# A change to a kernel

A Trainium2 kernel in raw Bass. Each change is traced through the code before it is run; then its result is given, and at the end why.

## The inputs

From the reference program:

~~~python
kernel_name = 'mk_recurrent_d1_jaxref_r4_aa4fe6'
_drawn_inputs = setup_inputs
def setup_inputs(seed: int=0):
    np.random.seed(seed)
    _w = jnp.asarray
    def _L0_attn_setup():
        import jax, jax.numpy as jnp
        import numpy as np
        D_MODEL = 512
        N_HEADS = 16
        SEQ_LEN = 512
        BATCH = 2
        BIAS_MAX = 8.0
        def alibi_bias(n_heads, seq_len, dtype):
            pos = jnp.arange(1 - seq_len, 1, dtype=dtype)
            m = jnp.arange(1, n_heads + 1, dtype=dtype) * (BIAS_MAX / n_heads)
            slopes = 1.0 / 2.0 ** m
            return pos[None, :] * slopes[:, None]
        key = jax.random.key(seed)
        k1, k2, k3 = jax.random.split(key, 3)
        s = 1.0 / np.sqrt(D_MODEL)
        x = jax.random.normal(k1, (BATCH, SEQ_LEN, D_MODEL), dtype=jnp.float32)
        Wqkv = jax.random.normal(k2, (3 * D_MODEL, D_MODEL), dtype=jnp.float32) * s
        b_qkv = jnp.zeros((3 * D_MODEL,), dtype=jnp.float32)
        Wout = jax.random.normal(k3, (D_MODEL, D_MODEL), dtype=jnp.float32) * s
        b_out = jnp.zeros((D_MODEL,), dtype=jnp.float32)
        return {'x': x, 'Wqkv': Wqkv, 'b_qkv': b_qkv, 'Wout': Wout, 'b_out': b_out}
    _L0_attn_in = _L0_attn_setup()
    def _L0_ffn_setup():
        import jax, jax.numpy as jnp
        import numpy as np
        DIM = 512
        HIDDEN = 2048
        NUM_EXPERTS = 2
        BATCH, SEQ = (4, 256)
        key = jax.random.key(seed)
        k1, k2, k3, k4 = jax.random.split(key, 4)
        x = jax.random.normal(k1, (BATCH, SEQ, DIM), dtype=jnp.float32)
        w_router = jax.random.normal(k2, (NUM_EXPERTS, DIM), dtype=jnp.float32) * (1.0 / np.sqrt(DIM))
        w_fc = jax.random.normal(k3, (NUM_EXPERTS, HIDDEN, DIM), dtype=jnp.float32) * (1.0 / np.sqrt(DIM))
        w_proj = jax.random.normal(k4, (NUM_EXPERTS, DIM, HIDDEN), dtype=jnp.float32) * (1.0 / np.sqrt(HIDDEN))
        return {'x': x, 'w_router': w_router, 'w_fc': w_fc, 'w_proj': w_proj}
    _L0_ffn_in = _L0_ffn_setup()
    _d = {'L0_attn_x': _L0_attn_in['x'], 'L0_attn_Wqkv': _L0_attn_in['Wqkv'], 'L0_attn_b_qkv': _L0_attn_in['b_qkv'], 'L0_attn_Wout': _L0_attn_in['Wout'], 'L0_attn_b_out': _L0_attn_in['b_out'], 'L0_ffn_w_router': _L0_ffn_in['w_router'], 'L0_ffn_w_fc': _L0_ffn_in['w_fc'], 'L0_ffn_w_proj': _L0_ffn_in['w_proj']}
    _x0 = _d['L0_attn_x']
    _d['L0_attn_x'] = jax.random.normal(jax.random.fold_in(jax.random.key(seed), 1), (8, 512, 512), dtype=_x0.dtype)
    del _x0
    return _d
def setup_inputs(seed=0):
    import zlib
    import numpy as np
    out = dict(_drawn_inputs(seed))
    spreads = {'L0_attn_b_qkv': (0.0, 0.1), 'L0_attn_b_out': (0.0, 0.1)}
    factors = {}
    for name, (base, spread) in spreads.items():
        noise = np.random.default_rng([zlib.crc32(name.encode()), seed]).standard_normal(out[name].shape)
        drawn = base * np.exp(spread * noise) if base else spread * noise
        out[name] = jnp.asarray(drawn.astype(out[name].dtype))
    for name, factor in factors.items():
        out[name] = (out[name] * factor).astype(out[name].dtype)
    return out
~~~

## The kernel

This version passes the check below. Parts that the changes do not touch are left out, as marked.

~~~python
import concourse.bass as bass
from concourse import mybir
from concourse.alu_op_type import AluOpType as ALU
from contextlib import ExitStack
import numpy as np
P = 128
B, S, D = 8, 512, 512
H, HD = 16, 32
TOK = B * S
KC = D // P
QB = S // P
HG = P // HD
# ... lines 13 to 27 left out
AX = mybir.AxisListType
RMAX = bass.bass_isa.ReduceOp.max
C_ID, C_LT, C_BASE, C_F, C_TOK, C_NSL, C_SLOT = 0, 128, 256, 768, 772, 776, 792
C_N = C_SLOT + SLOTS
(X_SWQ, X_RPM, X_SWO, X_SWR, X_PA, X_PM, X_PAO, X_PAR, X_CK, X_CC, X_CS, X_CR, X_T0, X_T1,
 X_S1, X_S2, X_CY, X_PA1, X_PA2, X_N) = range(20)
def constants():
    c = np.zeros((P, C_N), np.float32)
    p = np.arange(P)
    c[:, C_ID:C_ID + P] = np.eye(P)
    c[:, C_LT:C_LT + P] = p[:, None] < p[None, :]
    k = np.arange(S)
    c[:, C_BASE:C_BASE + S] = k[None, :] - (S - 1)
    c[:, C_BASE + S - P:C_BASE + S] += np.where(p[None, :] > p[:, None], MASK, 0.0)
    slope = 2.0 ** (-(np.arange(H) + 1) * 8.0 / H)
    for g in range(NG):
        c[:, C_F + g] = (HD ** -0.5) / slope[g * HG + p // HD]
    for i in range(QB):
        c[:, C_TOK + i] = i * P + p
    c[:, C_NSL:C_NSL + H] = -slope[None, :]
    c[:, C_SLOT:C_SLOT + SLOTS] = TT * np.arange(SLOTS)[None, :] + P
    return c
def wait(eng, sem, value, apart=None):
    if isinstance(value, int) and value <= 0:
        return
    eng.wait_ge(sem, value)
    if apart is not None and not isinstance(value, int):
        eng.sem_inc(apart, 1)
def within(n, lo, hi):
    return not isinstance(n, int) or lo <= n < hi
# ... lines 58 to 64 stand in the diff
        ("o", -1, 0), ("x", 1, 0), ("ctx", 0, 0), ("o", -1, 1), ("x", 1, 1),
        ("x", 1, 2), ("o", -1, 2), ("o", -1, 3), ("x", 1, 3),
        ("q", 1, 0), ("ctx", 0, 1), ("logits", 1, 0), ("k", 1, 0), ("q", 1, 1),
        ("k", 1, 1), ("v", 1, 0), ("ctx", 0, 2), ("rank", 1, 0), ("v", 1, 1),
        ("v", 1, 2), ("v", 1, 3)]
STEP = [(0, 1), (2,), (3,), (4,), (5, 6, 7), (8, 9), (10, 11), (12, 13),
        (14, 15), (16, 17), (18,), (19,), (20, 21), (23, 22), (24,), (25,)]
WMAX_AT = (5, 8, 12, 14)
WMAX_LAST = (2, 4, 9, 11)
ROUTE_AT = (1, 3, 5, 6)
# ... lines 75 to 80 stand in the diff
    return (b, n) if 0 <= n < H else ((b + 1, n - H) if n >= H else (b - 1, n + H))
def attention_block(nc, ctx, io, sc, conf, esum, mall, eslot, eint, tint, ebase):
    with ExitStack() as mem:
        sb = lambda n, s, d: mem.enter_context(nc.sbuf_tensor(n, s, d))
        wqkv = sb("wqkv", [P, KC, 2, 3 * D], F16)
        pt = sb("pt", [P, 2, HG, CAUSAL], F32)
        pr = sb("pr", [P, HG, CAUSAL], F32)
        v = sb("v", [P, 2, QB, D], F32)
        qs = sb("qs", [P, 2, HG, S], F16)
        ks = sb("ks", [P, 2, HG, S], F16)
        cx = sb("cx", [P, NG, 2, S], F16)
        bout = sb("bout", [P, D], F32)
        cf = sb("cf", [P, S], F32)
        xin = sb("xin", [P, QB, D], F32)
        xn = sb("xn", [P, QB, D], F32)
        xT = sb("xT", [P, 2, 2, KC, S], F16)
        stage = sb("stage", [P, 2, S], F32)
        pre = sb("pre", [P, 2, 2, S], F16)
        base = sb("base", [P, S], F32)
        so = sb("so", [P, QB, D], F32)
        wst = sb("wst", [P, 2048], F32)
        wout = sb("wout", [P, NG, 2, D], F16)
        wr = sb("wr", [P, KC, 2, E], F16)
        wr_f = sb("wr_f", [P, KC * E], F32)
        bqk = sb("bqk", [P, 3 * NG], F32)
        bqs = sb("bqs", [P, 3 * NG], F32)
        cq = sb("cq", [P, NG], F32)
        nsl = sb("nsl", [P, H], F32)
        lt16 = sb("lt16", [P, P], F16)
        ones16 = sb("ones16", [P, P], F16)
# ... lines 111 to 133 left out
        ex = sb("ex", [P, QB], F32)
        e16 = sb("e16", [P, QB + 1], F16)
        epre = sb("epre", [P, QB + 1], F16)
        ef = sb("ef", [P, QB + 1], F32)
        rk = sb("rk", [P, QB + 1], F32)
        t0 = sb("t0", [P, QB], F32)
        t1 = sb("t1", [P, QB], F32)
        pos = sb("pos", [P, QB], I32)
        meta = sb("meta", [P, QB, MROW], F32)
        psA = [mem.enter_context(nc.psum_tensor(f"psA{i}", [P, 512], F32)) for i in range(ABANKS)]
        psS = [mem.enter_context(nc.psum_tensor(f"psS{i}", [P, 512], F32)) for i in range(3)]
        psT = [mem.enter_context(nc.psum_tensor(f"psT{i}", [P, 512], F32)) for i in range(3)]
    rows = [psS[0][:, 0:P], psS[0][:, P:3 * P], psS[1][:, 0:3 * P], psS[2][:, 0:4 * P]]
    sem = lambda n: ctx.enter_context(nc.semaphore(n))
    names = ("const_in w_in wr_in bout_in largest absmax nmr_ready am_turned am_row am_spread scales biases w_split_hi w_split_lo setup "
             "ln_stats rstd_ready xn_ready xT_done xT_hi xT_lo V_done V_out "
             "qk_done qk_staged qk_hi qk_lo S_done ttr_done exp_done rden_done norm_done "
             "T_done T_act T_dve PV_done ctx_staged ctx_hi ctx_lo O_done O_evac "
             "R_done R_part R2_done logits_read rank_read e_ready nd_ready rexp_done meta_ready m_in wmax_in wmax_done "
             "apart_dve apart_sp apart_pool dve_link wm_link pool_link meta_out routed scaled "
             "fam_turned fam_row fam_spread").split()
    s = {n: sem(n) for n in names}
    x_in = [sem(f"x_in{i}") for i in range(QB)]
    s_out = [sem(f"s_out{i}") for i in range(QB)]
    wq_in = [sem(f"wq_in{i}") for i in range(KC)]
    stored = [sem("q_stored"), sem("k_stored")]
    stacked = [[sem(f"{n}_stacked{p}") for p in range(2)] for n in "qk"]
    wflat = pt[:, :, :, :].rearrange("p a h n -> p (a h n)")
    wq_f = wflat[:, 0:KC * 3 * D]
    wo_f = so
# ... lines 164 to 170 stand in the diff
            else:
                yield dst[0][:, :, w, c], dst[1][:, :, w, c], src[:, :, w, c], X_SWQ
        for g in range(NG):
            yield wout[:, g, 0, :], wout[:, g, 1, :], wo_f[:, g, :], X_SWO
    def job_count(b, p):
        kind, db, i = JOBS[p]
        if kind in ("logits", "rank"):
            return s[kind + "_read"], b + db + 1
        n = (b + db) * QB + i
        if kind == "ctx":
            return s["ctx_staged"], n + 1
        if kind in ("q", "k"):
            return s["qk_staged"], n * 2 + 1 + (kind == "k")
        return s[{"o": "O_evac", "x": "xT_lo", "v": "V_out"}[kind]], n + 1
    def first_rows(b, p):
# ... lines 186 to 192 stand in the diff
    def att_sync(sp, ffn):
        for i in range(QB):
            sp.sem_inc(s_out[i], 16)
        for i in range(QB):
            sp.dma_start(xin[:, i, :], io["x"][i * P:(i + 1) * P, :]).then_inc(x_in[i], 16)
            if i == 1:
                sp.dma_start(conf[:], io["const"]).then_inc(s["const_in"], 16)
        sp.dma_start(wr_f[:], io["wr"]).then_inc(s["wr_in"], 16)
        sp.dma_start(bqk[:], io["bqkv"]).then_inc(s["wr_in"], 16)
        for kc in range(KC):
            c = kc * 3 * D
            sp.dma_start(wq_f[:, c:c + 3 * D], io["wqkv"][:, c:c + 3 * D]).then_inc(wq_in[kc], 16)
        sp.dma_start(wo_f[:].rearrange("p g n -> p (g n)"), io["wout"]).then_inc(s["w_in"], 16)
        sp.dma_start(bout[:], io["bout"]).then_inc(s["bout_in"], 16)
        def stack(b, g):
            u = b * NG + g
            if not within(u, 0, NU):
                return
            par = g % 2
            for w, dst, parts in ((0, qs, (0, 1, 0, 1)), (1, ks, (0, 0, 1, 1))):
                wait(sp, s["qk_hi"], u * 2 + 1 + w, s["apart_sp"])
                wait(sp, s["qk_lo"], u * 2 + 1 + w, s["apart_sp"])
                wait(sp, stacked[w][par], (b * 2 + g // 2) * 64, s["apart_sp"])
                sp.dma_start(io["qk"][w, par].rearrange("a p n -> p a n"),
                             pre[:, w, :, :]).then_inc(stored[w], 16)
                wait(sp, stored[w], (u + 1) * 16, s["apart_sp"])
                wait(sp, s["S_done"], (u - 1) * 16, s["apart_sp"])
                for r in range(4):
                    sp.dma_start(dst[r * HD:(r + 1) * HD, par, :, :],
                                 io["qk"][w, par, parts[r]].rearrange("(j d) n -> d j n", j=HG)
                                 ).then_inc(stacked[w][par], 16)
        def iteration(b, odd):
# ... lines 225 to 261 left out
    def att_tensor(pe, ffn):
        def bank(b, p):
# ... lines 264 to 266 left out
            while True:
# ... lines 268 to 271 left out
                if job_exists(bb, q):
                    if JOBS[p] != ("q", 1, 0) or JOBS[q][0] != "x":
# ... lines 274 to 284 left out
        def job(b, odd, p, mid):
            kind, db, i = JOBS[p]
            batch, par = b + db, (odd + db) % 2
            if b == -1 and JOBS[p] in SPLIT_FOR:
                pe.wait_ge(s["w_split_lo"], SPLIT_FOR[JOBS[p]])
            if b == 0 and JOBS[p] in (("q", 0, 2), ("k", 0, 2)):
                pe.wait_ge(s["w_split_lo"], 7 + (kind == "k"))
            if b == 1 and (kind, i) == ("o", 0):
                pe.wait_ge(s["w_split_lo"], NSPLIT)
# ... lines 294 to 314 left out
            elif kind == "logits":
# ... lines 316 to 353 left out
            if r == 0:
                wait(pe, s["norm_done"], (h + 1) * QB)
            ps = psT[r]
            if r < 2:
                wait(pe, s["T_act"], h * 2 + r - 1)
            else:
                wait(pe, s["T_dve"], h)
            kbs = TJOBS[r]
            for kb in kbs:
                for i in range(kb, QB):
                    o = SEG[kb] - SEG[kbs[0]] + (i - kb) * P
                    c = ROWOFF[i] + kb * P
                    last = nc.tensor.transpose(ps[:, o:o + P], pr[:, j, c:c + P],
                                               conf[:, C_ID:C_ID + P])
            last.then_inc(s["T_done"], 1)
        def pv(b, g, par, psC):
            u = b * NG + g
            wait(pe, s["T_act"], (u + 1) * 8)
            wait(pe, s["T_dve"], (u + 1) * 4)
            if g == 0:
                wait(pe, s["V_out"], (b + 1) * QB)
            for kb in range(QB):
                w = S - kb * P
                for j in range(HG):
                    c = (g * HG + j) * HD
                    last = nc.tensor.matmul(
                        psC[j * HD:(j + 1) * HD, kb * P:S], v[:, par, kb, c:c + HD],
                        pt[:, g % 2, j, SEG[kb]:SEG[kb] + w], start=(kb == 0), stop=(kb == QB - 1))
            last.then_inc(s["PV_done"], 1)
        def iteration(b, odd):
# ... lines 384 to 390 stand in the diff
                    between()
                for n, p in enumerate(todo):
                    job(b, odd, p, between if n == 0 else lambda: None)
                ptrans(b, g, j, 2)
                if b == -1 and step == 7:
                    turn_maxima(slice(0, 4), 1)
                    spread_maxima(4, 1)
                if b == -1 and step == 10:
                    turn_maxima(slice(2, 3), 2)
                if b == -1 and step == 12:
                    spread_maxima(1, 2)
# ... lines 402 to 407 stand in the diff
                        pv(b + db, JOBS[p][2], (odd + db) % 2, bank(b, p))
                if b == B - 1 and step == 12:
                    pe.wait_ge(s["wm_link"], 4 * B)
                    pe.wait_ge(s["O_evac"], (B - 1) * QB)
                    nc.tensor.transpose(psA[0][0:2, 0:P], fam[:, 0:2], conf[:, C_ID:C_ID + P]).then_inc(s["fam_turned"], 1)
                if b == B - 1 and step == 13:
                    pe.wait_ge(s["fam_row"], 1)
                    nc.tensor.matmul(psA[0][:, 0:2], ones4[0:2, :], famd[:], start=True, stop=True
                                     ).then_inc(s["fam_spread"], 1)
                if (b, step) in ((B - 1, 14), (B, 0)):
                    ffn["xtrans"](pe, 0, int(b == B))
        def turn_maxima(cols, n):
            pe.wait_ge(s["absmax"], n)
            nc.tensor.transpose(psT[2][0:cols.stop - cols.start, 0:P], am[:, cols], conf[:, C_ID:C_ID + P]
                                ).then_inc(s["am_turned"], 1)
        def spread_maxima(k, n):
            pe.wait_ge(s["am_row"], n)
            nc.tensor.matmul(psT[2][:, 0:k], ones4[0:k, :], amd[0:k, 0:k], start=True, stop=True
                             ).then_inc(s["am_spread"], 1)
        pe.sem_inc(s["O_done"], 1)
        pe.wait_ge(s["const_in"], 16)
        batches(pe, iteration)
        ffn["tensor"](pe)
    def att_scalar(act, ffn):
# ... lines 432 to 438 stand in the diff
                act.wait_ge(s["biases"], 1)
        def read_out(kind, b, i, par, ps):
            if kind in ("q", "k"):
                w, n = int(kind == "k"), (b * NG + i) * 2
                wait(act, s["qk_done"], n + 1 + w)
                wait(act, s["qk_lo"], n - 1 + w)
                nc.scalar.activation(stage[:, w, :], ps[:], ACT.Identity,
                                     bias=bqs[:, w * NG + i:w * NG + i + 1],
                                     scale=cq[:, i:i + 1] if w == 0 else sc[:, X_CK:X_CK + 1]
                                     ).then_inc(s["qk_staged"], 1)
            elif kind == "ctx":
                u = b * NG + i
                wait(act, s["PV_done"], u + 1)
                wait(act, s["ctx_lo"], u)
                nc.scalar.activation(cf[:], ps[:], ACT.Identity, bias=bqs[:, 2 * NG + i:2 * NG + i + 1],
                                     scale=sc[:, X_CC:X_CC + 1]).then_inc(s["ctx_staged"], 1)
            elif kind == "x":
                if i == 0:
                    wait(act, s["V_done"], (b - 1) * QB)
                    wait(act, s["qk_done"], (b - 1) * 2 * NG)
                    wait(act, s["R_done"], b - 1)
                wait(act, s["xT_done"], b * QB + i + 1)
                nc.scalar.activation(xT[:, par, 0, :, i * P:(i + 1) * P],
                                     ps[:].rearrange("p (k n) -> p k n", k=KC),
                                     ACT.Copy, scale=1024.0).then_inc(s["xT_hi"], 1)
            elif kind == "v":
                wait(act, s["V_done"], b * QB + i + 1)
                if i == 0:
                    wait(act, s["PV_done"], (b - 1) * NG)
                nc.scalar.activation(v[:, par, i, :], ps[:], ACT.Copy,
                                     scale=2.0 ** -19).then_inc(s["V_out"], 1)
        def iteration(b, odd):
            more = within(b, -1, B - 1)
            for step in range(H):
                g, j = step // HG, step % HG
                if b == -1 and step in (8, 10, 12):
                    prepare(*{8: (0, 6), 10: (6, 7), 12: (7, 8)}[step])
                hd = b * H + step
                hb, h = head_at(b, step + E_LEAD)
                def turned(r):
                    if not within(b, 0, B):
                        return
                    kbs = TJOBS[r]
                    w = sum(S - kb * P for kb in kbs)
                    o = SEG[kbs[0]]
                    if r == 0 and j == 0:
                        wait(act, s["PV_done"], b * NG + g - 1)
                    wait(act, s["T_done"], hd * 3 + r + 1)
                    nc.scalar.activation(pt[:, g % 2, j, o:o + w], psT[r][:, 0:w], ACT.Copy
                                         ).then_inc(s["T_act"], 1)
                def exps(i):
                    if not within(hb, 0, B):
                        return
                    c = (h % HG) * QB + i
                    if i == 0:
                        wait(act, s["rden_done"], hb * H + h - HG + 1)
                    wait(act, s["ttr_done"], (hb * H + h) * QB + i + 1)
                    p_ = pr[:, h % HG, ROWOFF[i]:ROWOFF[i] + (i + 1) * P]
                    nc.scalar.activation(p_, p_, ACT.Exp, bias=mn[:, c:c + 1], scale=-1.0,
                                         accum_out=den[:, c:c + 1]).then_inc(s["exp_done"], 1)
                if j == (1 if b < B else 0):
                    for args in jobs(b, odd, step // HG * HG, ("ctx",)):
                        read_out(*args)
                turned(0)
                exps(0)
                exps(1)
                turned(1)
                exps(2)
                for args in jobs(b, odd, step):
                    read_out(*args)
                exps(3)
                if (b, step) == (B - 1, 15):
                    ffn["turn_hi"](act, 0, 0, 0)
                    ffn["split_hi"](act, range(0, 1))
                if (b, step) == (B, 0):
                    ffn["split_hi"](act, range(1, 3))
                    ffn["turn_hi"](act, 0, 1, 0)
                    ffn["split_hi"](act, range(3, 6))
                if b == -1 and 3 <= step < 6:
                    for i in {3: (0, 1), 4: (2,), 5: (3,)}[step]:
                        act.wait_ge(s["nmr_ready"], 1)
                        nc.scalar.activation(xn[:, i, :], xin[:, i, :], ACT.Identity, bias=nmr[:, i:i + 1],
                                             scale=rstd[:, 0, i:i + 1]).then_inc(s["xn_ready"], 1)
                if b == 0 and step in (8, 12):
                    prepare(step // 2 + 4, step // 2 + 6)
                if more and step == 12:
                    wait(act, s["nd_ready"], b + 2)
                    nc.scalar.activation(ex[:], nd[:], ACT.Exp).then_inc(s["rexp_done"], 1)
        batches(act, iteration)
        ffn["scalar"](act)
    def att_vector(dve, ffn):
        n_setup = [0]
        def setup(ins):
            n_setup[0] += 1
            ins.then_inc(s["setup"], 1)
# ... lines 534 to 549 left out
            def largest(c, src, *arrived):
                for sm, value in arrived:
                    dve.wait_ge(sm, value)
                nc.vector.tensor_reduce(am[:, c:c + 1], src, AX.X, ALU.max, apply_absolute_value=True)
            if step == 3:
                largest(1, bqk[:, :], (s["wr_in"], 32))
                largest(3, wr_f[:, :])
            for kc in {2: (0,), 1: (1,), 3: (2,), 4: (3,)}.get(step, ()):
                largest(4 + kc, wq_f[:, kc * 3 * D:(kc + 1) * 3 * D], (wq_in[kc], 16))
            if step == 4:
                nc.vector.memset(t1[:], 0.0).then_inc(s["largest"], 1)
                dve.wait_ge(s["largest"], 1)
                nc.vector.tensor_reduce(am[:, 0:1], am[:, 4:4 + KC], AX.X, ALU.max).then_inc(s["absmax"], 1)
        def low_parts(first, last):
            for n in range(first, last):
                hi, lo, src, c = list(weight_parts())[n]
                dve.wait_ge(s["w_split_hi"], n + 1)
                nc.vector.scalar_tensor_tensor(out=lo, in0=src, scalar=x(c), in1=hi, op0=ALU.mult,
                                               op1=ALU.subtract).then_inc(s["w_split_lo"], 1)
        def prepare(step):
            if step == 5:
                dve.wait_ge(s["const_in"], 16)
                dve.wait_ge(s["am_turned"], 1)
                setup(nc.vector.tensor_reduce(amx[:, 0:1], psT[2][0:4, 0:P], AX.X, ALU.max))
                ts(amd[:], conf[0:4, C_ID:C_ID + 4], amx[:, 0:1], None, ALU.mult).then_inc(s["am_row"], 1)
            if step == 6:
                dve.wait_ge(s["am_spread"], 1)
                setup(ts(amr[:, 0:4], psT[2][:, 0:4], 1e-9, None, ALU.max))
                pow2(x(X_PA), amr[:, 0:1])
                setup(nc.vector.reciprocal(x(X_SWQ), x(X_PA)))
# ... lines 580 to 586 stand in the diff
                ts(x(X_RPM, 3), x(X_RPM, 3), 2.0 ** 14, None, ALU.mult).then_inc(s["scales"], 1)
                dve.wait_ge(s["scales"], 2)
                setup(ts(x(X_T1), x(X_RPM), x(X_PA), None, ALU.mult))
                ts(x(X_CK), x(X_T1), 2.0 ** -24, None, ALU.mult)
                ts(x(X_CC), x(X_T1), 2.0 ** -20, None, ALU.mult)
                ts(x(X_CR), x(X_PAR), 2.0 ** -24, None, ALU.mult)
                ts(bqs[:], bqk[:], x(X_RPM), None, ALU.mult)
                setup(ts(cq[:], conf[:, C_F:C_F + NG], x(X_T1), None, ALU.mult))
# ... lines 595 to 607 stand in the diff
                setup(ts(base[:], conf[:, C_BASE:C_BASE + S], x(X_T0), None, ALU.mult))
            if step == 11:
                dve.wait_ge(s["am_turned"], 2)
                nc.vector.tensor_reduce(amd[0:1, 0:1], psT[2][0:1, 0:P], AX.X, ALU.max).then_inc(s["am_row"], 1)
                low_parts(6, 7)
# ... lines 613 to 625 stand in the diff
            if step == 12:
                low_parts(10, 12)
        def route(part):
            LAST = SLOTS - 1
            if part == 0:
                setup(ts(n0[:, 0:1], esum[:, 0:1], -1.0, float(TOK), ALU.mult, ALU.add))
                setup(ts(n0[:, 0:1], n0[:, 0:1], float(TOK - 1), None, ALU.min))
                setup(nc.vector.tensor_copy(n0i[:, 0:1], n0[:, 0:1]))
                setup(ts(n0i[:, 1:2], n0i[:, 0:1], P, None, ALU.bitwise_and))
            if part == 1:
                setup(ts(n0i[:, 0:1], n0i[:, 0:1], TOK - P, None, ALU.bitwise_and))
                setup(nc.vector.tensor_copy(n0[:, 1:3], n0i[:]))
                setup(ts(eslot[:], conf[:, C_SLOT:C_SLOT + SLOTS], n0[:, 0:1], None, ALU.is_gt))
                setup(ts(eslot[:, LAST:SLOTS], n0[:, 2:3], 1.0 / P, None, ALU.mult))
            if part == 2:
                setup(ts(n0[:, 3:4], n0[:, 1:2], -1.0, float(TOK - P), ALU.mult, ALU.add))
                setup(ts(tf[:], eslot[:], n0[:, 2:3], -1.0, ALU.mult, ALU.mult))
                setup(nc.vector.tensor_tensor(tf[:], tf[:], conf[:, C_SLOT:C_SLOT + SLOTS], ALU.add))
                setup(ts(tint[:], tf[:], 1.0 / P, -1.0, ALU.mult, ALU.add))
            if part == 3:
                setup(ts(tf[:, 0:1], eslot[:, LAST:SLOTS], n0[:, 3:4], n0[:, 1:2], ALU.mult, ALU.add))
                setup(ts(tint[:, LAST:SLOTS], tf[:, 0:1], 1.0 / P, None, ALU.mult))
                setup(ts(eint[:], eslot[:], eslot[:, 0:1], None, ALU.not_equal))
                setup(ts(ebase[:, 0:1], eslot[:, 0:1], 2.0 * HC, None, ALU.mult))
                ts(ebase[:, 1:2], eslot[:, 0:1], -2.0 * HC, 2.0 * HC, ALU.mult, ALU.add).then_inc(s["routed"], 1)
                dve.wait_ge(s["routed"], 1)
        def weight_row():
            dve.wait_ge(s["fam_turned"], 1)
            setup(nc.vector.tensor_reduce(fam[0:2, 3:4], psA[0][0:2, 0:P], AX.X, ALU.max))
            setup(ts(fam[0:2, 3:4], fam[0:2, 3:4], 1e-9, None, ALU.max))
# ... lines 656 to 665 left out
        def iteration(b, odd):
            nxt, par = b + 1, 1 - odd
# ... lines 668 to 677 left out
            def context_high(pb, pg):
                if within(pb, 0, B):
                    wait(dve, s["ctx_staged"], pb * NG + pg + 1)
                    wait(dve, s["O_done"], pb * QB + 1)
                    nc.vector.tensor_copy(cx[:, pg, 0, :], cf[:]).then_inc(s["ctx_hi"], 1)
            def last_low():
                dve.wait_ge(s["ctx_hi"], NU)
                nc.vector.tensor_tensor(cx[:, NG - 1, 1, :], cf[:], cx[:, NG - 1, 0, :],
                                        ALU.subtract).then_inc(s["ctx_lo"], 1)
            def ln_apply(i):
                if i == 0:
                    wait(dve, s["rstd_ready"], nxt + 1)
                wait(dve, s["xT_done"], b * QB + i + 1)
                nc.vector.tensor_scalar(xn[:, i, :], xin[:, i, :], mv[:, i, 0:1], rstd[:, par, i:i + 1],
                                        ALU.subtract, ALU.mult).then_inc(s["xn_ready"], 1)
            def read_out(kind, bj, i, pj, ps):
                if kind == "x":
                    wait(dve, s["xT_hi"], bj * QB + i + 1)
                    nc.vector.scalar_tensor_tensor(
                        out=xT[:, pj, 1, :, i * P:(i + 1) * P],
                        in0=ps[:].rearrange("p (k n) -> p k n", k=KC), scalar=1024.0,
                        in1=xT[:, pj, 0, :, i * P:(i + 1) * P], op0=ALU.mult, op1=ALU.subtract
                    ).then_inc(s["xT_lo"], 1)
                elif kind == "o":
                    wait(dve, s["O_done"], bj * QB + i + 2)
                    wait(dve, s_out[i], (bj + 1) * 16)
                    nc.vector.scalar_tensor_tensor(
                        out=so[:, i, :], in0=ps[:], scalar=x(X_CS),
                        in1=bout[:], op0=ALU.mult, op1=ALU.add).then_inc(s["O_evac"], 1)
                elif kind == "logits":
# ... lines 708 to 716 stand in the diff
                    w, n = int(kind == "k"), (bj * NG + i) * 2
                    wait(dve, s["qk_staged"], n + 1 + w)
                    wait(dve, stored[w], (bj * NG + i) * 16)
                    nc.vector.tensor_copy(pre[:, w, 0, :], stage[:, w, :]).then_inc(s["qk_hi"], 1)
            def choose(psR):
                wait(dve, s["R_done"], nxt + 1)
                wait(dve, s["R2_done"], nxt)
                ts(lg[:].rearrange("p i e -> p (i e)"), psR, x(X_CR), None, ALU.mult
                   ).then_inc(s["logits_read"], 1)
                if b >= 0:
                    choose_rest()
            def choose_rest():
                dve.wait_ge(s["logits_read"], nxt + 1)
                link(nc.vector.tensor_tensor(dl[:], lg[:, :, 1], lg[:, :, 0], ALU.subtract))
                nc.vector.scalar_tensor_tensor(out=nd[:], in0=dl[:], scalar=-1.0, in1=dl[:],
                                               op0=ALU.mult, op1=ALU.min).then_inc(s["nd_ready"], 1)
                link(ts(ef[:, 0:QB], dl[:], 0.0, None, ALU.is_gt))
                nc.vector.tensor_copy(e16[:, 0:QB], ef[:, 0:QB])
                link(nc.vector.tensor_copy(epre[:, 1:2], ef[:, 0:1]))
                for i in range(1, QB):
                    link(nc.vector.tensor_tensor(epre[:, i + 1:i + 2], epre[:, i:i + 1], ef[:, i:i + 1],
                                                 ALU.add))
                nc.vector.memset(t0[:, 0:1], 0.0).then_inc(s["e_ready"], 1)
            def place(psK):
                wait(dve, s["R2_done"], nxt + 1)
                wait(dve, s["rexp_done"], nxt + 1)
# ... lines 743 to 748 stand in the diff
                link(ts(t1[:], tid[:], -1.0, float(TOK - 1), ALU.mult, ALU.add))
                link(nc.vector.tensor_tensor(t1[:], t1[:], ef[:, 0:QB], ALU.mult))
                link(nc.vector.tensor_tensor(t0[:], t0[:], t1[:], ALU.add))
                nc.vector.tensor_copy(pos[:], t0[:])
                nc.vector.tensor_copy(meta[:, :, 0], tid[:])
                link(ts(t1[:], ex[:], 1.0, None, ALU.add))
                nc.vector.tensor_copy(meta[:, :, 2], ef[:, 0:QB])
                nc.vector.tensor_copy(meta[:, :, 3], mv[:, :, 0])
                nc.vector.tensor_copy(meta[:, :, 4], rstd[:, par, :])
                link(nc.vector.reciprocal(meta[:, :, 1], t1[:]))
                link(ts(tid[:], tid[:], float(S), None, ALU.add))
                nc.vector.memset(rk[:, 0:1], 0.0).then_inc(s["meta_ready"], 1)
            for step in range(H):
                g, j = step // HG, step % HG
                if b == -1:
                    if step != 1:
                        magnitudes(step)
                    prepare(step)
                    if step == 2:
                        dve.wait_ge(s["rstd_ready"], 1)
                        nc.vector.scalar_tensor_tensor(out=nmr[:], in0=mv[:, :, 0], scalar=-1.0, in1=rstd[:, par, :],
                                                       op0=ALU.mult, op1=ALU.mult).then_inc(s["nmr_ready"], 1)
                        magnitudes(1)
                hd = b * H + step
                hb, h = head_at(b, step + M_LEAD)
                def turned(r):
                    if not within(b, 0, B):
                        return
                    kbs = TJOBS[r]
                    w = sum(S - kb * P for kb in kbs)
# ... lines 779 to 787 left out
                    if i == 0:
                        wait(dve, s["T_done"], (hb * H + h - HG + 1) * 3)
                    w = (i + 1) * P
                    c = (h % HG) * QB + i
                    wait(dve, s["S_done"], (hb * H + h) * QB + max(i, 1) + 1, s["apart_dve"])
                    nc.vector.tensor_tensor_reduce(
                        out=pr[:, h % HG, ROWOFF[i]:ROWOFF[i] + w], in0=rows[i],
                        in1=base[:, S - w:S], scale=nsl[:, h:h + 1], scalar=3e38,
                        op0=ALU.add, op1=ALU.min, accum_out=mn[:, c:c + 1]).then_inc(s["ttr_done"], 1)
                rb, rh = head_at(b, step + N_LEAD)
                if within(rb, 0, B):
                    wait(dve, s["exp_done"], (rb * H + rh + 1) * QB)
                    wait(dve, s["norm_done"], (rb * H + rh - HG + 1) * QB)
                    c = (rh % HG) * QB
                    nc.vector.reciprocal(rden[:, c:c + QB], den[:, c:c + QB]).then_inc(s["rden_done"], 1)
                masked(0)
                masked(1)
                masked(2)
                masked(3)
                if step == (1 if b < B else 0):
                    context_high(b - 1, NG - 1)
                    if b == B:
                        last_low()
                if more and step < 2:
                    ln_stats(2 * step)
                    ln_stats(2 * step + 1)
                for args in jobs(b, odd, step, ("q", "k", "x", "o", "logits", "rank")):
                    read_out(*args)
                turned(2)
                if b == -1 and step != 9:
# ... lines 818 to 823 stand in the diff
                    ln_apply(step - 3)
                at = WMAX_AT if b < B - 1 else WMAX_LAST
                if within(b, 0, B) and step in at:
                    m = at.index(step)
                    c, lo = m // 2, m % 2 * (2048 // 2)
                    wait(dve, s["wmax_in"], (b * 2 + c + 1) * 16)
                    nc.vector.tensor_reduce(fam[:, 2:3], wst[:, lo:lo + 2048 // 2], AX.X, ALU.max,
                                            apply_absolute_value=True).then_inc(s["wmax_done"], 1)
                    dve.wait_ge(s["wmax_done"], b * 4 + m + 1)
                    nc.vector.tensor_tensor(fam[:, c:c + 1], fam[:, c:c + 1], fam[:, 2:3], ALU.max
                                            ).then_inc(s["wm_link"], 1)
                    dve.wait_ge(s["wm_link"], b * 4 + m + 1)
                if g and j == 3:
                    context_high(b, g - 1)
                if b == B - 1 and step in ROUTE_AT:
                    route(ROUTE_AT.index(step))
                if b == B - 1 and step in (8, 10):
                    dve.wait_ge(s["m_in"], 16)
                    ffn["fetch"](dve, step // 2 - 4, step // 2 - 4)
                if b == B - 1 and step == 13:
                    weight_row()
                    ffn["norm"](dve, 0, 0, 0)
                if b == B - 1 and step == 14:
                    weight_scales()
                if b == B - 1 and step == 15:
                    ffn["norm"](dve, 0, 1, 0)
                    ffn["turn_lo"](dve, 0, 0, 0)
                    ffn["split_lo"](dve, range(0, 1))
                if b == B and step in (0, 4, 5, 6):
                    ffn["split_lo"](dve, (range(1, 3), range(3, 4), range(4, 5), range(5, 6))[max(0, step - 3)])
# ... lines 854 to 858 left out
    def att_gpsimd(pool, ffn):
# ... lines 860 to 864 left out
        def iteration(b, odd):
            nxt, par = b + 1, 1 - odd
            more = within(b, -1, B - 1)
            for step in range(H):
# ... lines 869 to 887 left out
                for kind, bj, i, _, _ in jobs(b, odd, step, ("q", "k")):
# ... lines 889 to 922 left out
def ffn_block(nc, ctx, io, sc, conf, mall, eslot, eint, tint, ebase, rec, gidx, att, s_out, stored):
    sb = lambda n, s, d: ctx.enter_context(nc.sbuf_tensor(n, s, d))
    sem = lambda n: ctx.enter_context(nc.semaphore(n))
    bank = lambda n: ctx.enter_context(nc.psum_tensor(n, [P, 512], F32))
# ... lines 927 to 1272 left out
def build(nc, x, wqkv, bqkv, wout, bout, wr, wf, const, out):
# ... lines 1274 to 1278 left out
    with ExitStack() as ctx:
        sc = ctx.enter_context(nc.sbuf_tensor("sc", [P, X_N], F32))
        conf = ctx.enter_context(nc.sbuf_tensor("conf", [P, C_N], F32))
        esum = ctx.enter_context(nc.sbuf_tensor("esum", [P, 1], F32))
        mall = ctx.enter_context(nc.sbuf_tensor("mall", [P, TOK // P, MROW], F32))
        eslot = ctx.enter_context(nc.sbuf_tensor("eslot", [P, SLOTS], F32))
        eint = ctx.enter_context(nc.sbuf_tensor("eint", [P, SLOTS], I32))
        tint = ctx.enter_context(nc.sbuf_tensor("tint", [P, SLOTS], I32))
        ebase = ctx.enter_context(nc.sbuf_tensor("ebase", [P, E], I32))
        rec = ctx.enter_context(nc.sbuf_tensor("rec", [P, 4, TT // P * MROW], F32))
        gidx = ctx.enter_context(nc.sbuf_tensor("gidx", [P, 4, TT // P], I32))
        att, s_out, stored, programs = attention_block(nc, ctx, io, sc, conf, esum, mall, eslot, eint, tint, ebase)
        ffn = ffn_block(nc, ctx, io, sc, conf, mall, eslot, eint, tint, ebase, rec, gidx, att, s_out, stored)
        att_sync, att_tensor, att_scalar, att_vector, att_gpsimd = programs
        block = ctx.enter_context(nc.Block(no_gpsimd_drain=True))
# ... lines 1294 to 1334 left out
~~~

## The check

Each version is built for the chip and then run in the instruction-level simulator with its race detector on. The run must end, and the outputs must be finite and agree with the reference within bounds. A version can fail by a data race, a semaphore race, a deadlock, NaN or inf, wrong values, a read of memory that it has not written, or a refusal by the build. The simulator fills memory that was never written with NaN and refuses most reads of bytes that still belong to an earlier tile.

## Change 1, to the kernel above

~~~diff
--- before.py
+++ after.py
@@ -58,7 +58,7 @@
 def batches(eng, iteration):
     for b in range(-1, B + 1):
         iteration(b, b % 2)
-SPLIT_FOR = {("q", 1, 0): 1, ("logits", 1, 0): 2, ("k", 1, 0): 3, ("q", 1, 1): 4, ("k", 1, 1): 5,
+SPLIT_FOR = {("q", 1, 0): 1, ("logits", 1, 0): 3, ("k", 1, 0): 2, ("q", 1, 1): 4, ("k", 1, 1): 5,
              ("v", 1, 0): 6}
 NSPLIT = 12
 JOBS = [("q", 0, 2), ("ctx", -1, 3), ("k", 0, 2), ("q", 0, 3), ("k", 0, 3),
@@ -75,6 +75,8 @@
 NJOB = len(JOBS)
 ABANKS = 2
 S_LEAD, M_LEAD, E_LEAD, N_LEAD = 4, 3, 2, 1
+def step_jobs(b, step):
+    return STEP[step][::-1] if (b, step) == (-1, 9) else STEP[step]
 def job_exists(b, pos):
     return not isinstance(b, int) or 0 <= b + JOBS[pos][1] < B
 def head_at(b, n):
@@ -164,7 +166,7 @@
     def weight_parts():
         src = wq_f.rearrange("p (k w n) -> p k w n", k=KC, w=3)
         dst = [wqkv[:, :, a, :].rearrange("p k (w n) -> p k w n", w=3) for a in range(2)]
-        for w, c in ((0, slice(0, P)), (None, None), (1, slice(0, P)), (0, slice(P, 2 * P)), (1, slice(P, 2 * P)),
+        for w, c in ((0, slice(0, P)), (1, slice(0, P)), (None, None), (0, slice(P, 2 * P)), (1, slice(P, 2 * P)),
                      (2, slice(0, D)), (0, slice(2 * P, D)), (1, slice(2 * P, D))):
             if w is None:
                 yield wr[:, :, 0, :], wr[:, :, 1, :], wr_f[:].rearrange("p (k n) -> p k n", n=E), X_SWR
@@ -186,7 +188,7 @@
         kind, _, i = JOBS[p]
         return psT[i - 2] if b == -1 and kind == "x" and i >= 2 else None
     def jobs(b, odd, step, kinds=("q", "k", "v", "x", "o", "logits", "rank")):
-        for p in STEP[step]:
+        for p in step_jobs(b, step):
             kind, db, i = JOBS[p]
             if job_exists(b, p) and kind in kinds:
                 yield kind, b + db, i, (odd + db) % 2, first_rows(b, p) or psA[p % ABANKS]
@@ -384,7 +386,9 @@
             for step in range(H):
                 g, j = step // HG, step % HG
                 ptrans(b, g, j, 0)
-                todo = [p for p in STEP[step] if job_exists(b, p) and JOBS[p][0] != "ctx"]
+                todo = [p for p in step_jobs(b, step) if job_exists(b, p) and JOBS[p][0] != "ctx"]
+                late = [p for p in todo if b == 0 and JOBS[p][0] == "x"]
+                todo = [p for p in todo if p not in late]
                 def between():
                     ptrans(b, g, j, 1)
                 if not todo:
@@ -402,6 +406,8 @@
                 hb, h = head_at(b, step + S_LEAD)
                 if within(hb, 0, B):
                     scores(hb, h)
+                for p in late:
+                    job(b, odd, p, lambda: None)
                 for p in STEP[step]:
                     if JOBS[p][0] == "ctx" and job_exists(b, p):
                         db = JOBS[p][1]
@@ -432,7 +438,7 @@
         def prepare(first, last):
             act.wait_ge(s["scales"], 3 if first >= 8 else 1)
             for n, (hi, _, src, c) in list(enumerate(weight_parts()))[first:last]:
-                if n == 1:
+                if n == 2:
                     act.wait_ge(s["scales"], 2)
                 nc.scalar.activation(hi, src, ACT.Copy, scale=sc[:, c:c + 1]).then_inc(s["w_split_hi"], 1)
             if first == 0:
@@ -580,7 +586,7 @@
                 ts(x(X_SWQ), x(X_SWQ), 2.0 ** 14, None, ALU.mult).then_inc(s["scales"], 1)
                 dve.wait_ge(s["scales"], 1)
             if step == 8:
-                low_parts(0, 1)
+                low_parts(0, 2)
                 setup(ts(amr[:, 1:2], amr[:, 0:1], float(D), amr[:, 1:2], ALU.mult, ALU.add))
                 pow2(x(X_PM, 3), amr[:, 1:4])
                 setup(nc.vector.reciprocal(x(X_RPM, 3), x(X_PM, 3)))
@@ -595,13 +601,12 @@
                 ts(cq[:], cq[:], 2.0 ** -30, None, ALU.mult)
                 setup(nc.vector.tensor_tensor(bqs[:, 0:NG], bqs[:, 0:NG], conf[:, C_F:C_F + NG], ALU.mult))
                 ts(bqs[:, 0:NG], bqs[:, 0:NG], 2.0 ** -6, None, ALU.mult).then_inc(s["biases"], 1)
-                low_parts(1, 5)
+                low_parts(2, 5)
                 nc.vector.tensor_copy(lt16[:], conf[:, C_LT:C_LT + P])
                 setup(nc.vector.tensor_copy(tid[:], conf[:, C_TOK:C_TOK + QB]))
         def prepare_late(step):
-            if step == 8:
+            if step == 9:
                 low_parts(5, 6)
-            if step == 9:
                 setup(ts(x(X_T0), x(X_PM), x(X_PM), 2.0 ** -22, ALU.mult, ALU.mult))
                 setup(ts(nsl[:], conf[:, C_NSL:C_NSL + H], x(X_T0), None, ALU.mult))
                 setup(nc.vector.reciprocal(x(X_T0), x(X_T0)))
@@ -613,13 +618,14 @@
             if step == 13:
                 dve.wait_ge(s["am_spread"], 2)
                 setup(ts(amr[:, 2:3], psT[2][:, 0:1], 1e-9, None, ALU.max))
+            if step == 15:
+                low_parts(7, 8)
                 pow2(x(X_PAO), amr[:, 2:3])
                 setup(nc.vector.reciprocal(x(X_SWO), x(X_PAO)))
                 ts(x(X_SWO), x(X_SWO), 2.0 ** 14, None, ALU.mult).then_inc(s["scales"], 1)
                 dve.wait_ge(s["scales"], 3)
                 setup(ts(x(X_CS), x(X_PM), x(X_PAO), 2.0 ** -28, ALU.mult, ALU.mult))
                 dve.wait_ge(s["bout_in"], 16)
-                low_parts(7, 8)
         def out_weights(step):
             if step == 8:
                 low_parts(8, 10)
@@ -708,9 +714,9 @@
                     choose(ps[:, 0:QB * E])
                     if b == -1:
                         dve.wait_ge(s["w_in"], 16)
+                        prepare_late(9)
                         nc.vector.tensor_reduce(am[:, 2:3], wo_f[:].rearrange("p g n -> p (g n)"), AX.X, ALU.max,
                                                 apply_absolute_value=True).then_inc(s["absmax"], 1)
-                        prepare_late(9)
                 elif kind == "rank":
                     place(ps[:, 0:QB + 1])
                 else:
@@ -743,6 +749,9 @@
                 wait(dve, s["meta_out"], nxt * QB * 16)
                 nc.vector.tensor_scalar(rk[:], psK, esum[:, 0:1], None, ALU.add
                                         ).then_inc(s["rank_read"], 1)
+                if b >= 0:
+                    place_rest()
+            def place_rest():
                 dve.wait_ge(s["rank_read"], nxt + 1)
                 nc.vector.tensor_copy(esum[:, 0:1], rk[:, QB:QB + 1])
                 link(nc.vector.tensor_tensor(t0[:], tid[:], rk[:, 0:QB], ALU.subtract))
@@ -818,6 +827,8 @@
                     prepare_late(step)
                     if step == 10:
                         choose_rest()
+                    if step == 15:
+                        place_rest()
                 if b == 0:
                     out_weights(step)
                 if more and b >= 0 and 3 <= step < 7:
~~~

### Trace

1. Hunks, in order.
 - `SPLIT_FOR`: k(0) needs 2, logits needs 3.
 - `step_jobs`: reverses `STEP[9]` = (16,17) for b = -1.
 - `weight_parts`: k(0:P) becomes part 1 and wr part 2.
 - `jobs` and the tensor engine's `todo`: use `step_jobs`. x jobs of b = 0 become `late`, after `scores`.
 - Scalar `prepare`: the `scales` 2 wait moves to n == 2.
 - Vector `prepare(8)`: `low_parts(0, 2)`, later `low_parts(2, 5)`.
 - `prepare_late`: part 5 moves from step 8 to 9, and part 7 plus the X_PAO/X_SWO/X_CS work from 13 to 15.
 - Logits read-out: `prepare_late(9)` goes ahead of the `wo_f` maximum.
 - `place` splits; for b = -1, `place_rest` runs at step 15.

2. Part numbering. The parts are 0 q0, 1 k0, 2 wr, 3 q1, 4 k1, 5 v, 6 q rest, 7 k rest, 8..11 out. `SPLIT_FOR` asks 1 for q0, 2 for k0, 3 for logits, 4 and 5 for q1 and k1, 6 for v. Each equals the part index plus one. The b = 0 wait `7 + (kind == "k")` gives 7 for part 6 and 8 for part 7. The counts agree.

3. Can the scale waits cycle? Scalar step 8 runs `prepare(0, 6)`: `scales` >= 1, parts 0 and 1 with X_SWQ, then `scales` >= 2, then parts 2 to 5. Vector raises `scales` to 1, runs `low_parts(0, 2)` on `w_split_hi` 1 and 2, then raises `scales` to 2. Both high parts precede the second wait. X_SWR is first used at part 2, after that wait. Vector raises `biases` before `low_parts(2, 5)`. No cycle.

4. k ahead of logits at b = -1, step 9. Job 17 uses `psA[1]` and job 16 uses `psA[0]`, so the swap shares no bank. Tensor, scalar and vector take the same `step_jobs` order. Vector's k read-out waits `qk_staged`, which scalar raises after the k matmuls, before any need for `logits_read`. Job 18 (`psA[0]`) comes in step 10, after both. This closes.

5. Part 5 inside `prepare_late(9)`. It waits `w_split_hi` 6, which scalar reaches in step 8. The v job in step 12 waits 6. `base` and `nsl` are written at step 9, and the first `masked` use is `head_at(-1, 13 + 3)` = (0, 0) at step 13. `absmax` 2 comes later on vector, and tensor waits for it at step 10 before vector's step 11 wait on `am_turned` 2. No cycle.

6. Late x jobs, b = 0, steps 4..7. Step 4: o(-1,0) does not exist, so `todo` is empty and `between()` runs directly; `scores(0, 8)` follows, then x(1,0) in `psA[0]`, then the ctx job in `psA[1]`. Scalar's `xT_hi` and vector's `xT_lo` wait on that x job. Do the scores need anything after those read-outs? Vector calls `masked` for head 7 ahead of its `read_out` loop, and scalar's `exps(0..2)` also come earlier. Step 5: x(1,1) reuses `psA[1]` after ctx; scalar reads ctx at j == 1 before its x read-out. Tensor's bank bookkeeping is partly left out, but position order in each bank is unchanged. No printed cycle.

7. Deferred scale work. `amr[:, 2:3]` is still taken from `psT[2]` at step 13, so that bank is released as early as before. X_SWO is first used by scalar `prepare(8, 10)` at b = 0, step 8, behind `scales` 3. X_CS is first used by an o read-out of b = 1. Vector reaches `scales` 3 at step 15 of b = -1. This holds.

8. `place_rest` at step 15. `rk` was copied from PSUM at step 13, and `rank_read` frees the bank there. `ex` is next written at b = 0, step 12, behind `nd_ready` 2. `ef`, `mv` and `tid` are next rewritten by vector itself later. `meta` and `meta_ready` arrive later; the GpSimd wait on them is left out.

9. Part 7 at step 15: what storage does it read? `wflat = pt[...]` and `wq_f = wflat[:, 0:KC * 3 * D]`, so the source is inside `pt`. Part 7 is w = 1, n = 256..511: flat columns k*1536 + 768 .. k*1536 + 1023. For k = 0 that is 768..1023. `CAUSAL` must hold 128*(4+3+2+1) = 1280 columns, so this lies in `pt[:, 0, 0, :]`, the region of head 0 of batch 0.

10. Who overwrites it? At b = 0, step 0, scalar's `turned(0)` and `turned(1)` write `pt[:, 0, 0, o:o + w]`. With key blocks of 512, 384, 256 and 128 columns laid out in order, kb = 1 occupies 512..895 and covers 768..895. `SEG` and `TJOBS` are left out. A group holding both kb 1 and kb 2 would need 640 columns, more than one 512-column bank. In the natural layout the vector engine therefore cannot own all of 768..1023, and scalar writes part of it.

11. Is the vector read ordered before that write? Scalar waits `T_done`; tensor's transposes wait `norm_done` of head 0; that follows `rden_done` of head 0. At b = -1, step 15, `head_at(-1, 16)` = (0, 0), so `rden_done` is raised near the top of the step. `masked(0..3)`, the read-outs, and only then `prepare_late(15)` with `low_parts(7, 8)` come after. The chain that releases scalar begins ahead of part 7's read. In the old position, step 13, part 7 preceded `rden_done` on vector.

12. Do other waits restore the order? Tensor's q(0,2) job waits `w_split_lo` 7, meaning part 6 only; its r = 1 transposes are issued as `mid` of that job. The wait for 8 is in k(0,2) at step 1, after head 0 is transposed. Scalar's `exps` for head 2 wait `ttr_done`, raised by `masked` earlier in vector step 15. `PV_done` at u = 0 is skipped. `w_split_hi` comes from scalar itself. The Trainium skill's overview page says engines run in parallel and meet only through semaphores, so vector's program order alone does not hold scalar.

13. One possible rescue is GpSimd waiting `meta_ready` before normalising head 0: `meta_ready` is raised after part 7. Those GpSimd lines are left out, so no printed line supplies that order.

14. Weighing. The renumbering, reordered k, late x and deferred rank all close. The exposed place is part 7 reading staging columns in `pt` after `rden_done` has released scalar's overwrite of head 0. A detector would meet it as an unordered vector read against a scalar write; the wrong weights that might follow would come later. The forecast is a data race, with unseen GpSimd order and `TJOBS` as the doubt.

Verdict before the run: it fails with a data race (chance of passing: 36 in 100).

### Result

The version failed with a data race.

~~~text
RaceCondition: Single-core race (core 0)
WRITE(pt) without proper synchronization with prior op READ(pt) which is DVE instruction #107, but this WRITE is only synchronized with DVE instructions through #106.
Prior Instruction I-32324 : DVE TensorScalarPtr wait:S[w_split_hi]>=8 out=[dt.float16@wqkv_set+2304:[[12288, 128], [3072, 4], [1, 256]]] in=[dt.float32@pt_set+768:[[10240, 128], [1536, 4], [1, 256]], dt.float32@sc_set:[[19, 128], [1, 1]], dt.float16@wqkv_set+768:[[12288, 128], [3072, 4], [1, 256]]] op0=AluOpType.mult reverse0=False op1=AluOpType.subtract reverse1=False apply_transpose=False is_tensor_scalar_addr=False is_scalar_tensor_tensor=True is_tensor_tensor_scan=False negate_second_output=False  update:S[w_split_lo]++1
Current Instruction I-29007 : ACT Activation wait:S[T_done]>=2 out=[dt.float32@pt_set+512:[[10240, 128], [1, 512]]] in=[dt.float32@psT1_set:[[512, 128], [1, 512]], 0, 1, 0] func=ActivationFunctionType.Copy  update:S[T_act]++1
~~~

## Trying a fix

Steps 9 to 12 found this: the `pt_set+768` read waiting `w_split_hi` >= 8 is `low_parts(7, 8)` at step 15; the `pt_set+512` write waiting `T_done` >= 2 is scalar's `turned(1)` for head 0. Part 7 must precede `rden_done`, so only its read returns to step 13.

~~~diff
--- before.py
+++ after.py
@@ -619,6 +619,6 @@
                 dve.wait_ge(s["am_spread"], 2)
                 setup(ts(amr[:, 2:3], psT[2][:, 0:1], 1e-9, None, ALU.max))
+                low_parts(7, 8)
             if step == 15:
-                low_parts(7, 8)
                 pow2(x(X_PAO), amr[:, 2:3])
                 setup(nc.vector.reciprocal(x(X_SWO), x(X_PAO)))
~~~

At step 13 the read precedes the vector engine's `rden_done` of head 0, which releases the chain to `T_done`, so scalar's write is ordered after it. `w_split_hi` reaches 8 in scalar step 12, as before the change, and no count moves. The `X_PAO`, `X_SWO` and `X_CS` work stays at step 15. The remaining risk is later: the deferred rank work and late x jobs meet left-out waits. A pass is likely. Chance of passing: 88 in 100.

The patched version passed the check.

The run confirms that part 7's low part at step 13 clears the race, and that the late x jobs and deferred rank work pass; it was not run on a chip. The patch cures the fault and gives up only that line's deferral, so the `X_PAO` work stays at step 15. "Part 7 must precede `rden_done`" is too strong: a scalar wait for `w_split_lo` >= 8 before head 0's `turned(1)` would also order the pair. The try's claim about the order also rests on left-out lines: the GpSimd code that takes `rden_done` of head 0 to `norm_done` is not printed, and the passing run supports that link.

## Why change 1 failed

The deciding rule is the message's: a write is safe only if its waits reach every earlier read of those bytes on another engine. The Trainium skill's overview agrees: engines run in parallel, and unsynchronised access to one memory is a real hazard. Before the change, program order on the vector engine put part 7's read ahead of the reciprocal for head 0, so the increment that released the transposes covered it. A chip could compute k's low weights from attention data; not run.

The trace in hindsight. The forecast was right. Steps 9 to 12 decided it.

Step 10 rested on a guessed layout. The message's write is 512 columns wide, which fits kb 1 with kb 3 (384 + 128 = 512), not kb 1 with kb 2 (640), so scalar alone covers 768..1023. Step 13 left open whether GpSimd holds head 0 behind `meta_ready`; the race shows that nothing there ordered the pair. Steps 6 and 8 also leaned on left-out lines (bank bookkeeping, `ln_stats`, GpSimd's use of `meta`); the patched version leaves those edits unchanged and passes, so the simulator objects to none of them.

To carry over. When a change moves a read of a staging area that aliases a later buffer, find each overwrite by another engine and check that it waits, directly or through other engines, for an increment on the moved read itself, on a later compute instruction of the reading engine or on a drain after it. An increment raised before the read, even in the same step, does not cover it.
